# Windowed attention, linear attention with depthwise convolution, and an MLP

A Trainium2 kernel in raw Bass, and a series of changes to it. Each change is traced through the code, then its result is given.

For each of four images, held in `ximg` in turn, the kernel runs windowed softmax attention over strips, then linear attention whose context sums in `bank[6]`, then a loop over 28 blocks of 448 columns with a depthwise convolution, a projection and an MLP. In the block loop each compute engine runs its own `step_d` with several blocks in flight: the tensor engine issues `lq`, `project`, `attention_out`, `fc1` and `fc2`, the scalar engine evacuates PSUM and writes high parts, and the vector engine accumulates nine taps in `bank[5]` and writes low parts. GPSIMD makes the low parts of the hidden layer and adds the residual. Tiles indexed by `bb` alternate between two halves, and each PSUM bank is reused by several producers. Semaphores that count once per block, tap or hidden chunk order the block loop.

## The inputs

The reference program's inputs, by name, type and shape:

~~~text
x: float32 [4, 128, 112, 112]
L0_conv_ln_gamma: float32 [128]
L0_conv_ln_beta: float32 [128]
L0_conv_w_qkv: float32 [384, 128]
L0_conv_b_qkv: float32 [384]
L0_conv_w_out: float32 [128, 128]
L0_conv_b_out: float32 [128]
L1_conv_Wqkv: float32 [128, 384]
L1_conv_bqkv: float32 [384]
L1_conv_dw_w: float32 [128, 1, 3, 3]
L1_conv_dw_b: float32 [128]
L1_conv_Wproj: float32 [128, 128]
L1_conv_bproj: float32 [128]
L1_conv_bn1_g: float32 [128]
L1_conv_bn1_b: float32 [128]
L1_conv_bn1_m: float32 [128]
L1_conv_bn1_v: float32 [128]
L1_conv_alpha1: float32 [1]
L1_conv_Wfc1: float32 [128, 1024]
L1_conv_bfc1: float32 [1024]
L1_conv_Wfc2: float32 [1024, 128]
L1_conv_bfc2: float32 [128]
L1_conv_bn2_g: float32 [128]
L1_conv_bn2_b: float32 [128]
L1_conv_bn2_m: float32 [128]
L1_conv_bn2_v: float32 [128]
L1_conv_alpha2: float32 [1]
~~~

## The kernel

This version passes the check below. Parts that the changes do not touch are left out, as marked.

~~~python
from contextlib import ExitStack
import numpy as np
import concourse.bass as bass
from concourse import mybir
F32 = mybir.dt.float32
BF16 = mybir.dt.bfloat16
F32R = mybir.dt.float32r
ALU = mybir.AluOpType
ACT = mybir.ActivationFunctionType
AX = mybir.AxisListType
P = 128
NIMG, C, H, W = 4, 128, 112, 112
HW = H * W
WIN, NH, HD = 8, 8, 16
STRIP_ROWS = WIN
STRIPS = H // STRIP_ROWS
STRIP = STRIP_ROWS * W
GROUP_PAIRS = (4, 3)
GROUP_FIRST = (0, 4)
GROUPS = 2 * STRIPS
QUADS = 4
VCOLS = 2 * (HD + 1)
BLOCK_ROWS = 4
BLOCK = BLOCK_ROWS * W
BLOCKS = H // BLOCK_ROWS
CM = 1024
NF = CM // P
QUADS_D = BLOCKS // 4
SPLIT_J = (0, 1, 2, 4, 5)
NS = len(SPLIT_J)
WHOLE_J = tuple(j for j in range(NF) if j not in SPLIT_J)
FC1_BANKS = 4
FC2_LAG = 4
CTX_LAG = 2
QW = W + 2
RING = 4 * BLOCK_ROWS + 2
KV_TILES = STRIP // P
KV_CHUNKS = ((0, 2), (2, 2), (4, 2), (6, 1))
TAPS = [(dy, dx) for dy in range(3) for dx in range(3)]
NTAP = len(TAPS)
GN_EPS, LN_EPS, BN_EPS = 1e-5, 1e-5, 1e-5
VEC = ["gamma", "beta", "bq", "bk", "bout", "dwb", "bproj", "g1", "b1", "m1", "v1", "a1", "bfc2",
       "g2", "b2", "m2", "v2", "a2", "mask_lo", "mask_hi", "bv", "blq"]
NVEC = len(VEC)
WMATS = ["wq", "wk", "wv", "wout", "lwq", "lwk", "lwv", "wproj"]
CMATS = ["ident", "gmat", "cmask", "bias_lk", "bias_lv"]
def build(nc, x_d, vec_d, fc1b_d, dw_d, wm_d, cm_d, w1_d, w2_d, sel_d, out_d):
    with ExitStack() as ctx:
        def sb(name, shape, dt=F32, stack=ctx):
            return stack.enter_context(nc.sbuf_tensor(name, shape, dt))
        def sem(name):
            return ctx.enter_context(nc.semaphore(name))
        ximg = sb("ximg", [P, HW])
        vec = sb("vec", [P, NVEC])
        fc1b = sb("fc1b", [P, NF])
        dw = sb("dw", [P, 9])
        wm = sb("wm", [P, len(WMATS), P])
        cm = sb("cm", [P, len(CMATS), P])
        w1s = [sb(f"w1_{n}", [P, CM], F32R) for n in ("hi", "lo")]
        w2 = sb("w2", [P, NF, P])
        w2s = [sb(f"w2_{n}", [P, NS, P], F32R) for n in ("hi", "lo")]
        lws = [sb(f"lw_{n}", [P, 4, P], F32R) for n in ("hi", "lo")]
        ctxs = [sb(f"ctx_{n}", [P, P], F32R) for n in ("hi", "lo")]
        oring = sb("oring", [P, RING, QW])
        ident16 = sb("ident16", [P, P], BF16)
        sel16 = sb("sel16", [32, 16, P], BF16)
        neghalf = sb("neghalf", [P, 4])
        par = sb("par", [P, 16])
        gstats = sb("gstats", [P, GROUPS, 6])
        mv = sb("mv", [P, 2])
        gmv = sb("gmv", [P, 2])
        gdev = sb("gdev", [P, 2])
        gcoef = sb("gcoef", [P, 4])
        ctxm = sb("ctxm", [P, P])
        gpar = sb("gpar", [P, 2])
        vx = sb("vx", [P, 2, 8, QUADS, VCOLS])
        qbd = sb("qbd", [P, 2, 8, QUADS, 64])
        mx = sb("mx", [P, 2, 32], BF16)
        def v(name, n=1):
            k = VEC.index(name)
            return vec[:, k:k + n]
        def wmat(name):
            return wm[:, WMATS.index(name), :]
        def cmat(name):
            return cm[:, CMATS.index(name), :]
        PAR = ["bq_s", "bk_lo", "bk_hi", "s1", "B1", "cb", "s2", "B2", "r1", "r2", "K1", "K2"]
        def par_(name):
            k = PAR.index(name)
            return par[:, k:k + 1]
# ... lines 90 to 123 left out
        ql = sb("ql", [P, 2, BLOCK], F32R)
        dwh = sb("dwh", [P, BLOCK], F32R)
        dwl = sb("dwl", [P, BLOCK], F32R)
        ub = sb("ub", [P, 2, BLOCK])
# ... lines 128 to 137 left out
        bank = [ctx.enter_context(nc.psum_tensor(f"bank{n}", [P, 512], F32)) for n in range(8)]
# ... lines 139 to 193 left out
        lq_mm = sem("lq_mm")
        qh_ready = sem("qh_ready")
        ql_ready = sem("ql_ready")
        weights_hi = sem("weights_hi")
# ... lines 198 to 203 left out
        o_mm = sem("o_mm")
        o_ready = sem("o_ready")
        tap_ready = sem("tap_ready")
        dwh_ready = sem("dwh_ready")
        dwl_ready = sem("dwl_ready")
        proj_mm = sem("proj_mm")
# ... lines 210 to 223 left out
        NCONST = 8
        def windows(s, gg):
            w0, n = 2 * GROUP_FIRST[gg], 2 * GROUP_PAIRS[gg]
            a = ximg[:, bass.ds(s * STRIP, STRIP)]
            return a.rearrange("p (r w c) -> p w r c", r=WIN, w=W // WIN)[:, w0:w0 + n]
        def by_window(t, gg):
            n = 2 * GROUP_PAIRS[gg]
            return t[:, 0:64 * n].rearrange("p (w r c) -> p w r c", r=WIN, c=WIN)
        def group_loop(eng, i, step, prologue, epilogue):
            prologue(i * GROUPS)
            def strip(s, g0):
                for gg in range(2):
                    def near(k, g=g0 + gg if g0 is not None else None):
                        return g is None or 0 <= g + k < GROUPS
                    step(i * GROUPS + s * 2 + gg, s, gg, near)
# ... lines 239 to 243 left out
        def block_loop(eng, i, step):
            def four(h, b0):
                for u in range(4):
                    def near(k, b=b0 + u if b0 is not None else None):
                        return b is None or 0 <= b + k < BLOCKS
                    step(i * BLOCKS + h * 4 + u, h * 2 + u // 2, h * 4 + u, u, near)
            four(0, 0)
            with eng.Fori(1, QUADS_D - 2) as h:
                four(h, None)
            four(QUADS_D - 2, BLOCKS - 8)
            four(QUADS_D - 1, BLOCKS - 4)
        def ring_rows(u):
            return slice(1 + BLOCK_ROWS * u, 1 + BLOCK_ROWS * (u + 1))
        def ring_copies(u, prev, after):
            return ([(RING - 1, 0)] if u == 0 and prev else []) + \
                   ([(0, BLOCK_ROWS - 1)] if u == 3 and after else [])
        def hold(eng):
            eng.sem_inc(waits_passed, 1)
# ... lines 262 to 272 left out
            def store(i, b, bb, B):
                sp.wait_ge(y_ready, B + 1)
                sp.dma_start(out_d[bass.ds(i, 1), :, bass.ds(b * BLOCK, BLOCK)].rearrange("a p n -> p (a n)"),
                             yb[:, bb, :]).then_inc(y_stored[bb], 16)
# ... lines 277 to 300 left out
        def _(pool):
# ... lines 302 to 327 left out
            def prologue(G):
                ln_rstd(G, 0)
                ln_rstd(G + 1, 1)
            def residual(G, s, gg):
                pool.wait_ge(ob_ready, G + 1)
                hold(pool)
                xw = windows(s, gg)
                g.tensor_tensor(xw, xw, by_window(ob[:, gg, :], gg), ALU.add).then_inc(x1_ready, 1)
            def step(G, s, gg, near):
                if near(-2):
                    residual(G - 2, s - 1, gg)
                if near(2):
                    ln_rstd(G + 2, gg)
            def epilogue(G0):
                for gg in range(2):
                    residual(G0 + GROUPS - 2 + gg, STRIPS - 1, gg)
            with pool.Fori(0, NIMG) as i:
# ... lines 345 to 352 left out
                def residual_d(B, b, bb):
                    pool.wait_ge(wb_ready, B + 1)
                    hold(pool)
                    g.tensor_tensor(xw[:, bb, :], wb[:, bb, :], ximg[:, bass.ds(b * BLOCK, BLOCK)],
                                    ALU.add).then_inc(xw_ready, 1)
                def step_d(B, s, b, u, near):
                    if u == 0 and not near(4):
                        pool.wait_ge(tap_ready, (B + 1) * NTAP)
                        hold(pool)
                        g.memset(oring[:, 0, :], 0.0)
                        g.memset(oring[:, RING - 1, :], 0.0).then_inc(pad_ready, 1)
                    for k in range(NS):
                        pool.wait_ge(hh_ready, B * NS + k + 1)
                        g.tensor_tensor(hl[:, k, :], hf[:, k % 2, :], hh[:, k, :].bitcast(F32),
                                        ALU.subtract).then_inc(hl_ready, 1)
                    if near(1):
                        residual_d(B + 1, b + 1, (u + 1) % 2)
# ... lines 370 to 372 left out
        def _(act):
            a = nc.scalar
            act.wait_ge(consts_loaded, 16 * NCONST)
            a.activation(w1s[0][:], w1f[:], ACT.Copy)
            for k, j in enumerate(SPLIT_J):
                a.activation(w2s[0][:, k, :], w2[:, j, :], ACT.Copy)
            a.activation(lws[0][:], wm[:, WMATS.index("lwq"):WMATS.index("lwq") + 4, :], ACT.Copy)\
                .then_inc(weights_hi, 1)
            act.wait_ge(par_ready, 1)
            def xn_evac(G, gg):
                n = P * GROUP_PAIRS[gg]
                act.wait_ge(xnt_mm, G + 1)
                a.activation(xn[:, gg, 0:n], bank[5][:, 0:n], ACT.Identity, bias=v("beta"),
                             scale=v("gamma")).then_inc(xn_ready, 1)
# ... lines 387 to 408 left out
            def ot_evac(G, gg):
                n = P * GROUP_PAIRS[gg]
                act.wait_ge(ot_mm, G + 1)
                a.activation(ot[:, gg, 0:n], bank[4][:, 0:n], ACT.Identity, bias=v("bv")).then_inc(ot_ready, 1)
            def ob_evac(G, gg):
                n = P * GROUP_PAIRS[gg]
                act.wait_ge(out_mm, G + 1)
                a.activation(ob[:, gg, 0:n], bank[5][:, 0:n], ACT.Identity, bias=v("bout"))\
                    .then_inc(ob_ready, 1)
            def prologue(G):
                xn_evac(G, 0)
                qk_evac(G, 0)
                xn_evac(G + 1, 1)
            def step(G, s, gg, near):
                if near(-2):
                    act.wait_ge(lnrs_ready, G + 1)
                    ob_evac(G - 2, gg)
                if near(1):
                    qk_evac(G + 1, 1 - gg)
                exps(G, gg)
                if near(2):
                    xn_evac(G + 2, gg)
                if near(-1):
                    ot_evac(G - 1, 1 - gg)
            def epilogue(G0):
                act.wait_ge(x1_ready, G0 + GROUPS - 2)
                ob_evac(G0 + GROUPS - 2, 0)
                ot_evac(G0 + GROUPS - 1, 1)
                ob_evac(G0 + GROUPS - 1, 1)
            with act.Fori(0, NIMG) as i:
                group_loop(act, i, step, prologue, epilogue)
                def high_strip(s, sp):
                    act.wait_ge(tfull_ready, i * STRIPS + s + 1)
                    a.activation(tsth[:, sp, :], tfull[:, sp, :], ACT.Copy).then_inc(tsth_ready, 1)
                def strip_c(s):
                    for cc, (_, n) in enumerate(KV_CHUNKS):
                        K = (i * STRIPS + s) * len(KV_CHUNKS) + cc
                        act.wait_ge(kv_ready, K + 1)
                        a.activation(krel[:, cc, 0:n, :], kv[:, cc, 0:n, 0, :], ACT.Relu)\
                            .then_inc(krel_ready, 1)
                high_strip(0, 0)
                with act.Fori(0, STRIPS // 2 - 1) as h:
                    high_strip(h * 2 + 1, 1)
                    strip_c(h * 2)
                    high_strip(h * 2 + 2, 0)
                    strip_c(h * 2 + 1)
                high_strip(STRIPS - 1, 1)
                strip_c(STRIPS - 2)
                strip_c(STRIPS - 1)
                def tb_high(B, bb):
                    act.wait_ge(tf_ready, B + 1)
                    a.activation(tbh[:, bb, :], tf[:, bb, :], ACT.Copy).then_inc(tbh_ready, 1)
                def q_high(B, bb, prev=True, n=4):
                    act.wait_ge(lq_mm, B + 1)
                    if prev:
                        act.wait_ge(ql_ready, B)
                    a.activation(qf[:], bank[n][:, 0:BLOCK], ACT.Relu, bias=v("blq"))
                    a.activation(qh[:, bb, :], bank[n][:, 0:BLOCK], ACT.Relu, bias=v("blq"))\
                        .then_inc(qh_ready, 1)
                def o_read(B, u, prev=True, after=True, n=4):
                    act.wait_ge(o_mm, B + 1)
                    rows = bank[n][:, 0:BLOCK].rearrange("p (r c) -> p r c", c=W)
                    for ring, row in ring_copies(u, prev, after):
                        a.activation(oring[:, ring, 1:W + 1], rows[:, row, :], ACT.Copy)
                    a.activation(oring[:, ring_rows(u), 1:W + 1], rows, ACT.Copy).then_inc(o_ready, 1)
                def dw_high(B):
                    act.wait_ge(tap_ready, (B + 1) * NTAP)
                    a.activation(dwh[:], bank[5][:, 0:BLOCK], ACT.Copy).then_inc(dwh_ready, 1)
                def scaled_x(B, b, bb):
                    a.activation(ub[:, bb, :], ximg[:, bass.ds(b * BLOCK, BLOCK)], ACT.Identity,
                                 bias=gpar[:, 1:2], scale=gpar[:, 0:1]).then_inc(u_ready, 1)
                def t1_high(B, bb):
                    act.wait_ge(t1_ready, B + 1)
                    a.activation(t1h[:, bb, :], t1[:, bb, :], ACT.Copy).then_inc(t1h_ready, 1)
                    a.activation(wb[:, bb, :], t1[:, bb, :], ACT.Identity, bias=par_("K2"),
                                 scale=par_("s2")).then_inc(wb_ready, 1)
                def hidden(B, j):
                    H = B * NF + j
                    act.wait_ge(h_mm, H + 1)
                    if j not in SPLIT_J:
                        a.activation(hw[:, WHOLE_J.index(j), :], bank[j % FC1_BANKS][:, 0:BLOCK], ACT.Gelu,
                                     bias=fc1b[:, j:j + 1]).then_inc(hf_ready, 1)
                        return
                    k = SPLIT_J.index(j)
                    if k >= 2:
                        act.wait_ge(hl_ready, B * NS + k - 1)
                    a.activation(hf[:, k % 2, :], bank[j % FC1_BANKS][:, 0:BLOCK], ACT.Gelu,
                                 bias=fc1b[:, j:j + 1]).then_inc(hf_ready, 1)
                    act.wait_ge(hf_ready, H + 1)
                    a.activation(hh[:, k, :], hf[:, k % 2, :], ACT.Copy).then_inc(hh_ready, 1)
                def step_d(B, s, b, u, near):
                    if near(1):
                        scaled_x(B + 1, b + 1, (u + 1) % 2)
                    for j in range(NF):
                        hidden(B, j)
                        if j == 0 and near(1):
                            dw_high(B + 1)
                        if j == 1 and near(4):
                            q_high(B + 4, u % 2)
                        if j == 2 and near(5):
                            tb_high(B + 5, (u + 1) % 2)
                        if j == 6 and near(1):
                            t1_high(B + 1, (u + 1) % 2)
                    if near(4):
                        o_read(B + 4, u, after=near(5))
                B0 = i * BLOCKS
                act.wait_ge(gpar_ready, i + 1)
                tb_high(B0, 0)
                tb_high(B0 + 1, 1)
                q_high(B0, 0, prev=False, n=0)
                tb_high(B0 + 2, 0)
                q_high(B0 + 1, 1, n=1)
                for k in range(2, 4):
                    o_read(B0 + k - 2, k - 2, prev=False, n=4 + k)
                    tb_high(B0 + k + 1, (k + 1) % 2)
                    q_high(B0 + k, k % 2, n=k)
                o_read(B0 + 2, 2, n=6)
                scaled_x(B0, 0, 0)
                dw_high(B0)
                o_read(B0 + 3, 3, n=7)
                t1_high(B0, 0)
                block_loop(act, i, step_d)
        @block.vector
        def _(dve):
            d = nc.vector
            dve.wait_ge(consts_loaded, 16 * NCONST)
            d.tensor_copy(ident16[:], cmat("ident"))
            d.tensor_copy(sel16[:].rearrange("p a b -> p (a b)"), sel_f[:]).then_inc(consts_cast, 1)
            d.tensor_scalar(par_("bq_s"), v("bq"), float(HD) ** -0.5, None, ALU.mult)
            d.tensor_tensor(par_("bk_lo"), v("bk"), v("mask_lo"), ALU.mult)
            d.tensor_tensor(par_("bk_hi"), v("bk"), v("mask_hi"), ALU.mult)
            d.tensor_scalar(par_("s1"), v("v1"), BN_EPS, None, ALU.add).then_inc(par_sq, 1)
            d.tensor_scalar(par_("s2"), v("v2"), BN_EPS, None, ALU.add).then_inc(par_sq, 1)
            dve.wait_ge(ones_set, 5)
            for s in range(2):
                c = (HD + 1) * s + HD
                for b in range(2):
                    d.memset(vx[64 * s:64 * s + 64, b, :, :, c:c + 1], 1.0)
            dve.wait_ge(par_chain, 2)
            d.tensor_tensor(par_("r1"), par_("r1"), v("g1"), ALU.mult)
            d.tensor_tensor(par_("r2"), par_("r2"), v("g2"), ALU.mult).then_inc(par_chain, 1)
            dve.wait_ge(par_chain, 3)
            d.tensor_tensor(par_("B1"), v("m1"), par_("r1"), ALU.mult)
            d.tensor_tensor(par_("B2"), v("m2"), par_("r2"), ALU.mult)
            d.tensor_tensor(par_("s1"), par_("r1"), v("a1"), ALU.add)
            d.tensor_tensor(par_("s2"), par_("r2"), v("a2"), ALU.add).then_inc(par_chain, 1)
            dve.wait_ge(par_chain, 4)
            d.tensor_tensor(par_("B1"), v("b1"), par_("B1"), ALU.subtract)
            d.tensor_tensor(par_("B2"), v("b2"), par_("B2"), ALU.subtract)
            dve.wait_ge(cb_mm, 1)
            d.tensor_tensor(par_("cb"), bank[7][:, 0:1], v("bproj"), ALU.add).then_inc(par_chain, 1)
            dve.wait_ge(par_chain, 5)
            d.scalar_tensor_tensor(par_("K1"), par_("cb"), par_("s1"), par_("B1"), ALU.mult, ALU.add)
            d.scalar_tensor_tensor(par_("K2"), v("bfc2"), par_("s2"), par_("B2"), ALU.mult, ALU.add)\
# ... lines 563 to 583 left out
            def gn_apply(G, s, gg):
                d.tensor_scalar(by_window(xg[:, gg, :], gg), windows(s, gg), gcoef[:, 0:1],
                                gcoef[:, 1:2], ALU.mult, ALU.add).then_inc(xg_ready, 1)
# ... lines 587 to 614 left out
            def cast_qk(G, gg):
                n = GROUP_PAIRS[gg]
                dve.wait_ge(q_ready, G + 1)
                d.tensor_copy(q16[:, gg, 0:2 * n], qbd[:, gg, 0:2 * n])
                dve.wait_ge(k_ready, G + 1)
                d.tensor_copy(k16[:, gg, 0:2 * n], kx[:, gg, 0:2 * n]).then_inc(qk16_ready, 1)
            def maxima(G, gg):
                dve.wait_ge(smax_mm, G + 1)
                for b in range(GROUP_PAIRS[gg]):
                    m = d.tensor_reduce(mx[:, gg, 8 * b:8 * b + 8],
                                        bank[b][:].rearrange("p (e k) -> p e k", k=64), AX.X, ALU.max)
                m.then_inc(max_ready, 1)
            def mt_evac(G, gg):
                dve.wait_ge(mt_mm, G + 1)
                d.tensor_copy(mt16[:, gg, :], bank[4][0:32, 0:64].bitcast(BF16)).then_inc(mt_ready, 1)
# ... lines 630 to 647 left out
            def strip_stats(s, G):
                dve.wait_ge(x1_ready, G)
                for h in range(2):
                    src = ximg[:, bass.ds(s * STRIP + h * BLOCK, BLOCK)]
                    m = d.bn_stats(gstats[:, bass.ds(s * 2 + h, 1), :].rearrange("p a c -> p (a c)"), src)
                return m
            def step(G, s, gg, near):
# ... lines 655 to 668 left out
                if near(1):
                    v_evac(G + 1, 1 - gg)
                if gg == 1 and near(-2):
                    strip_stats(s - 1, G - 1)
            def epilogue(G0):
                normalise(G0 + GROUPS - 1, 1, 0)
                normalise(G0 + GROUPS - 1, 1, 1)
                strip_stats(STRIPS - 1, G0 + GROUPS).then_inc(gst_ready, 1)
            def loaded_stats(s):
                for h in range(2):
                    src = ximg[:, bass.ds(s * STRIP + h * BLOCK, BLOCK)]
                    m = d.bn_stats(gstats[:, bass.ds(s * 2 + h, 1), :].rearrange("p a c -> p (a c)"), src)
                return m
# ... lines 682 to 685 left out
            def image(i, next_image):
# ... lines 687 to 693 left out
                def norm_strip(s, sp, reuse=True):
                    if reuse:
                        dve.wait_ge(tstl_ready, i * STRIPS + s - 1)
                    d.tensor_scalar(tfull[:, sp, :], ximg[:, bass.ds(s * STRIP, STRIP)], gcoef[:, 0:1],
                                    gcoef[:, 1:2], ALU.mult, ALU.add).then_inc(tfull_ready, 1)
# ... lines 699 to 714 left out
                def norm_block(B, b, bb):
                    d.tensor_scalar(tf[:, bb, :], ximg[:, bass.ds(b * BLOCK, BLOCK)], gcoef[:, 0:1],
                                    gcoef[:, 1:2], ALU.mult, ALU.add).then_inc(tf_ready, 1)
                def tb_low(B, bb):
                    dve.wait_ge(tbh_ready, B + 1)
                    d.tensor_tensor(tbl[:, bb, :], tf[:, bb, :], tbh[:, bb, :].bitcast(F32), ALU.subtract)\
                        .then_inc(tbl_ready, 1)
                def q_low(B, bb):
                    dve.wait_ge(qh_ready, B + 1)
                    d.tensor_tensor(ql[:, bb, :], qf[:], qh[:, bb, :].bitcast(F32), ALU.subtract)\
                        .then_inc(ql_ready, 1)
                def taps(B, u, k0, k1, last, first=False):
                    acc = bank[5][:, 0:BLOCK].rearrange("p (r c) -> p r c", c=W)
                    for k in range(k0, k1):
                        dy, dx = TAPS[k]
                        if k == 0:
                            if not first:
                                dve.wait_ge(dwl_ready, B)
                            dve.wait_ge(o_ready, B + 1 if last else B + 2)
                            if last:
                                dve.wait_ge(pad_ready, i + 1)
                        else:
                            dve.wait_ge(tap_ready, B * NTAP + k)
                        src = oring[:, BLOCK_ROWS * u + dy:BLOCK_ROWS * (u + 1) + dy, dx:dx + W]
                        if k == 0:
                            m = d.tensor_scalar(acc, src, dw[:, k:k + 1], None, ALU.mult)
                        else:
                            m = d.scalar_tensor_tensor(acc, src, dw[:, k:k + 1], acc, ALU.mult, ALU.add)
                        m.then_inc(tap_ready, 1)
                def dw_low(B):
                    dve.wait_ge(dwh_ready, B + 1)
                    d.tensor_tensor(dwl[:], bank[5][:, 0:BLOCK], dwh[:].bitcast(F32), ALU.subtract)\
                        .then_inc(dwl_ready, 1)
                def mix(B, bb):
                    dve.wait_ge(u_ready, B + 1)
                    dve.wait_ge(proj_mm, B + 1)
                    d.scalar_tensor_tensor(t1[:, bb, :], bank[4][:, 0:BLOCK], par_("s1"), ub[:, bb, :],
                                           ALU.mult, ALU.add).then_inc(t1_ready, 1)
                def t1_low(B, bb):
                    dve.wait_ge(t1h_ready, B + 1)
                    d.tensor_tensor(t1l[:, bb, :], t1[:, bb, :], t1h[:, bb, :].bitcast(F32),
                                    ALU.subtract).then_inc(t1l_ready, 1)
                def finish(B, s, bb, reuse):
                    if reuse:
                        dve.wait_ge(y_stored[bb], (i * STRIPS + s) * 16)
                    dve.wait_ge(xw_ready, B + 1)
                    dve.wait_ge(ff_mm, B + 1)
                    d.scalar_tensor_tensor(yb[:, bb, :], bank[6 + bb][:, 0:BLOCK], par_("s2"), xw[:, bb, :],
                                           ALU.mult, ALU.add).then_inc(y_ready, 1)
                def next_stats(s, sp):
                    dve.wait_ge(x_loaded[sp], (i + 1) * (16 * STRIPS // 2) + s * 8 + (16 - 8 * sp))
                    hold(dve)
                    return loaded_stats(s)
                def step_d(B, s, b, u, near):
                    if near(-1):
                        finish(B - 1, s - (u + 1) % 2, (u + 1) % 2, near(-3))
                    if near(1):
                        dw_low(B + 1)
                    if near(5):
                        norm_block(B + 5, b + 5, (u + 1) % 2)
                    if near(2):
                        taps(B + 2, (u + 2) % 4, 0, 3, not near(3))
                    if near(4):
                        q_low(B + 4, u % 2)
                    if near(5):
                        tb_low(B + 5, (u + 1) % 2)
                    if near(2):
                        taps(B + 2, (u + 2) % 4, 3, 6, not near(3))
                    if near(1):
                        mix(B + 1, (u + 1) % 2)
                    if near(2):
                        taps(B + 2, (u + 2) % 4, 6, 8, not near(3))
                    if near(1):
                        t1_low(B + 1, (u + 1) % 2)
                    if near(2):
                        taps(B + 2, (u + 2) % 4, 8, 9, not near(3))
                    if next_image and u % 2 == 1 and near(-4):
                        next_stats(s - 2, u // 2)
                B0 = i * BLOCKS
                d.tensor_scalar(gpar[:, 0:1], gcoef[:, 0:1], par_("s1"), None, ALU.mult)
                d.scalar_tensor_tensor(gpar[:, 1:2], gcoef[:, 1:2], par_("s1"), par_("K1"), ALU.mult,
                                       ALU.add).then_inc(gpar_ready, 1)
                dve.wait_ge(tstl_ready, (i + 1) * STRIPS)
                for b in range(2):
                    norm_block(B0 + b, b, b)
                    tb_low(B0 + b, b)
                dve.wait_ge(ctx_mm, (i + 1) * (STRIPS * len(KV_CHUNKS)))
                d.tensor_tensor(ctxm[:], bank[6][:, 0:P], cmat("cmask"), ALU.mult).then_inc(ctxm_ready, 1)
                dve.wait_ge(ctxm_ready, i * 3 + 1)
                d.tensor_copy(ctxs[0][:], ctxm[:]).then_inc(ctxm_ready, 1)
                dve.wait_ge(ctxm_ready, i * 3 + 2)
                d.tensor_tensor(ctxs[1][:], ctxm[:], ctxs[0][:].bitcast(F32), ALU.subtract)\
                    .then_inc(ctxm_ready, 1)
                q_low(B0, 0)
                norm_block(B0 + 2, 2, 0)
                tb_low(B0 + 2, 0)
                q_low(B0 + 1, 1)
                norm_block(B0 + 3, 3, 1)
                tb_low(B0 + 3, 1)
                q_low(B0 + 2, 0)
                taps(B0, 0, 0, NTAP, False, first=True)
                norm_block(B0 + 4, 4, 0)
                tb_low(B0 + 4, 0)
                q_low(B0 + 3, 1)
                dw_low(B0)
                taps(B0 + 1, 1, 0, 4, False)
                mix(B0, 0)
                taps(B0 + 1, 1, 4, NTAP, False)
                t1_low(B0, 0)
                block_loop(dve, i, step_d)
                finish((i + 1) * BLOCKS - 1, STRIPS - 1, 1, True)
                if next_image:
                    next_stats(STRIPS - 2, 0)
                    next_stats(STRIPS - 1, 1).then_inc(gst_ready, 1)
            with dve.Fori(0, NIMG - 1) as i:
                image(i, True)
            image(NIMG - 1, False)
        @block.tensor
        def _(pe):
            mm = nc.tensor.matmul
            tr = nc.tensor.transpose
            pe.wait_ge(consts_loaded, 16 * NCONST)
            pe.wait_ge(consts_cast, 1)
            mm(bank[7][:, 0:1], wmat("wproj"), v("dwb"), start=True, stop=True).then_inc(cb_mm, 1)
            pe.wait_ge(weights_lo, 1)
            def group_norm(n):
                pe.wait_ge(gmv_ready, n + 1)
                mm(bank[7][:, 0:2], cmat("gmat"), mv[:], start=True, stop=True).then_inc(gmean_mm, 1)
                pe.wait_ge(gdev_ready, n + 1)
                mm(bank[7][:, 2:3], cmat("gmat"), gdev[:, 0:1], start=True, stop=True).then_inc(gvar_mm, 1)
            def ln_transpose(G, gg):
                pe.wait_ge(xg_ready, G + 1)
                for t in range(GROUP_PAIRS[gg]):
                    m = tr(bank[5][:, P * t:P * t + P], xg[:, gg, P * t:P * t + P], cmat("ident"))
                m.then_inc(xt_mm, 1)
            def ln_back(G, gg):
                pe.wait_ge(xc_ready, G + 1)
                for t in range(GROUP_PAIRS[gg]):
                    m = tr(bank[5][:, P * t:P * t + P], xc[:, gg, P * t:P * t + P], cmat("ident"))
                m.then_inc(xnt_mm, 1)
            def project_q(G, gg):
                n = P * GROUP_PAIRS[gg]
                pe.wait_ge(xn_ready, G + 1)
                mm(bank[4][:, 0:n], wmat("wq"), xn[:, gg, 0:n], start=True, stop=True).then_inc(q_mm, 1)
            def project_k(G, gg):
                n = P * GROUP_PAIRS[gg]
                mm(bank[5][:, 0:n], wmat("wk"), xn[:, gg, 0:n], start=True, stop=True).then_inc(k_mm, 1)
            def project_v(G, gg):
                for t in range(GROUP_PAIRS[gg]):
                    m = mm(bank[4][:, P * t:P * t + P], xn[:, gg, P * t:P * t + P], wmat("wv"),
                           start=True, stop=True)
                m.then_inc(v_mm, 1)
# ... lines 867 to 875 left out
            def transpose_maxima(G, gg):
                pe.wait_ge(max_ready, G + 1)
                tr(bank[4][0:32, 0:64].bitcast(BF16), mx[:, gg, :], ident16[:]).then_inc(mt_mm, 1)
# ... lines 879 to 896 left out
            def out_transpose(G, gg):
                pe.wait_ge(oh_ready, G * 2 + 2)
                for t in range(GROUP_PAIRS[gg]):
                    m = tr(bank[4][:, P * t:P * t + P], oh[:, gg, P * t:P * t + P], cmat("ident"))
                m.then_inc(ot_mm, 1)
            def out_project(G, gg):
                n = P * GROUP_PAIRS[gg]
                pe.wait_ge(ot_ready, G + 1)
                mm(bank[5][:, 0:n], wmat("wout"), ot[:, gg, 0:n], start=True, stop=True).then_inc(out_mm, 1)
# ... lines 906 to 914 left out
            def step(G, s, gg, near):
# ... lines 916 to 923 left out
                if near(1):
                    if not near(-2):
                        pe.wait_ge(v_ready, G + 1)
                    project_q(G + 1, ng)
# ... lines 928 to 957 left out
            def epilogue(G0):
                G = G0 + GROUPS - 1
# ... lines 960 to 966 left out
            with pe.Fori(0, NIMG) as i:
# ... lines 968 to 971 left out
                def lkv(s, sp, cc):
                    t0, n = KV_CHUNKS[cc]
                    for t in range(n):
                        c = slice(P * (t0 + t), P * (t0 + t) + P)
                        for k, (x, w) in enumerate(((tsth, lws[0]), (tsth, lws[1]), (tstl, lws[0]))):
                            if cc == 0 and t == 0 and k == 2:
                                pe.wait_ge(tstl_ready, i * STRIPS + s + 1)
                            m = mm(bank[2 + cc][:, 2 * P * t:2 * P * t + 2 * P], x[:, sp, c],
                                   w[:, 1:3, :].rearrange("p a b -> p (a b)"), start=(k == 0), stop=(k == 2))
                    m.then_inc(kv_mm, 1)
                def context(K, cc, first=False, last=False):
                    n = KV_CHUNKS[cc][1]
                    pe.wait_ge(krel_ready, K + 1)
                    for t in range(n):
                        m = mm(bank[6][:, 0:P], krel[:, cc, t, :], kv[:, cc, t, 1, :],
                               start=(first and t == 0), stop=(last and t == n - 1), skip_group_check=True)
                    m.then_inc(ctx_mm, 1)
                NK = len(KV_CHUNKS)
                def strip_c(s, sp, first):
                    pe.wait_ge(tsth_ready, i * STRIPS + s + 1)
                    for cc in range(NK):
                        lkv(s, sp, cc)
                        if cc >= CTX_LAG or not first:
                            context((i * STRIPS + s) * NK + cc - CTX_LAG, (cc - CTX_LAG) % NK,
                                    first=(first and cc == CTX_LAG))
                strip_c(0, 0, True)
                strip_c(1, 1, False)
                with pe.Fori(1, STRIPS // 2) as h:
                    for sp in range(2):
                        strip_c(h * 2 + sp, sp, False)
                for cc in range(NK - CTX_LAG, NK):
                    context((i + 1) * (STRIPS * NK) - NK + cc, cc, last=(cc == NK - 1))
                def split_mm(out, w, x, start=True, stop=True):
                    mm(out, w[0], x[0], start=start, stop=False)
                    mm(out, w[1], x[0], start=False, stop=False)
                    return mm(out, w[0], x[1], start=False, stop=stop)
                def lq(B, bb, n=4):
                    pe.wait_ge(tbh_ready, B + 1)
                    pe.wait_ge(tbl_ready, B + 1)
                    split_mm(bank[n][:, 0:BLOCK], [w[:, 0, :] for w in lws],
                             [tbh[:, bb, :], tbl[:, bb, :]]).then_inc(lq_mm, 1)
                def attention_out(B, bb, n=4):
                    pe.wait_ge(ql_ready, B + 1)
                    split_mm(bank[n][:, 0:BLOCK], [c[:] for c in ctxs], [qh[:, bb, :], ql[:, bb, :]])\
                        .then_inc(o_mm, 1)
                def project(B):
                    pe.wait_ge(dwl_ready, B + 1)
                    split_mm(bank[4][:, 0:BLOCK], [w[:, 3, :] for w in lws], [dwh[:], dwl[:]])\
                        .then_inc(proj_mm, 1)
                def fc1(B, bb, j):
                    if j >= FC1_BANKS:
                        pe.wait_ge(hf_ready, B * NF + j - FC1_BANKS + 1)
                    out = bank[j % FC1_BANKS][:, 0:BLOCK]
                    if j == 0:
                        pe.wait_ge(t1l_ready, B + 1)
                    split_mm(out, [x[:, P * j:P * j + P] for x in w1s], [t1h[:, bb, :], t1l[:, bb, :]])\
                        .then_inc(h_mm, 1)
                def fc2(B, bb, j):
                    out = bank[6 + bb][:, 0:BLOCK]
                    first, last = j == 0, j == NF - 1
                    if j in SPLIT_J:
                        k = SPLIT_J.index(j)
                        pe.wait_ge(hl_ready, B * NS + k + 1)
                        m = split_mm(out, [w[:, k, :] for w in w2s], [hh[:, k, :], hl[:, k, :]],
                                     start=first, stop=last)
                    else:
                        pe.wait_ge(hf_ready, B * NF + j + 1)
                        m = mm(out, w2[:, j, :], hw[:, WHOLE_J.index(j), :], start=first, stop=last)
                    if last:
                        m.then_inc(ff_mm, 1)
                def step_d(B, s, b, u, near):
                    bb = u % 2
                    for j in range(NF):
                        fc1(B, bb, j)
                        if j >= FC2_LAG:
                            fc2(B, bb, j - FC2_LAG)
                        if j == 1 and near(4):
                            pe.wait_ge(o_ready, B + 4)
                            lq(B + 4, bb)
                        if j == 5 and near(1):
                            if near(4):
                                pe.wait_ge(qh_ready, B + 5)
                            project(B + 1)
                    if near(4):
                        pe.wait_ge(t1_ready, B + 2)
                        attention_out(B + 4, bb)
                    for j in range(NF - FC2_LAG, NF):
                        fc2(B, bb, j)
                B0 = i * BLOCKS
                lq(B0, 0, n=0)
                lq(B0 + 1, 1, n=1)
                pe.wait_ge(ctxm_ready, i * 3 + 3)
                for k in range(4):
                    if k >= 2:
                        pe.wait_ge(o_ready, B0 + k - 1)
                    attention_out(B0 + k, k % 2, n=6 + k % 2)
                    if k < 2:
                        lq(B0 + k + 2, k % 2, n=k + 2)
                project(B0)
                block_loop(pe, i, step_d)
_HEAD_ORDER = np.concatenate([np.arange(HD) + HD * (j + 4 * s) for j in range(QUADS) for s in range(2)])
def _constants():
    eye = np.eye(P, dtype=np.float32)
    grp = np.arange(P) // (C // 32)
    gmat = (grp[:, None] == grp[None, :]).astype(np.float32) * np.float32(0.25)
    head = np.arange(P) // HD
    cmask = (head[:, None] == head[None, :]).astype(np.float32) * np.float32(HD ** -0.5)
    sel = np.zeros((32, 16, P), np.float32)
    for r in range(32):
        sel[r, r // 2, 64 * (r % 2):64 * (r % 2) + 64] = -1.0
    mask_lo = ((np.arange(P) // HD) % 2 == 0).astype(np.float32)
    return eye, gmat, cmask, sel, mask_lo, np.float32(1) - mask_lo
def kernel(**inputs):
    import concourse.bacc as _bacc
    from concourse.bass_utils import run_bass_kernel_spmd as _run
    a = {k: np.asarray(t) for k, t in inputs.items()}
    eye, gmat, cmask, sel, mask_lo, mask_hi = _constants()
    o = _HEAD_ORDER
    wqkv, bqkv = a["L0_conv_w_qkv"], a["L0_conv_b_qkv"]
    lw, lb = a["L1_conv_Wqkv"], a["L1_conv_bqkv"]
    col = {
        "gamma": a["L0_conv_ln_gamma"], "beta": a["L0_conv_ln_beta"], "bq": bqkv[0:C][o],
        "bk": bqkv[C:2 * C][o], "bout": a["L0_conv_b_out"], "dwb": a["L1_conv_dw_b"],
        "bproj": a["L1_conv_bproj"], "g1": a["L1_conv_bn1_g"], "b1": a["L1_conv_bn1_b"],
        "m1": a["L1_conv_bn1_m"], "v1": a["L1_conv_bn1_v"], "a1": np.broadcast_to(a["L1_conv_alpha1"], (C,)),
        "bfc2": a["L1_conv_bfc2"], "g2": a["L1_conv_bn2_g"], "b2": a["L1_conv_bn2_b"],
        "m2": a["L1_conv_bn2_m"], "v2": a["L1_conv_bn2_v"],
        "a2": np.broadcast_to(a["L1_conv_alpha2"], (C,)), "mask_lo": mask_lo, "mask_hi": mask_hi,
        "bv": bqkv[2 * C:][o], "blq": lb[0:C],
    }
    vec = np.stack([col[n] for n in VEC], axis=1)
    wmats = {
        "wq": wqkv[0:C][o].T, "wk": wqkv[C:2 * C][o].T, "wv": wqkv[2 * C:][o].T,
        "wout": a["L0_conv_w_out"][:, o].T, "lwq": lw[:, 0:C], "lwk": lw[:, C:2 * C],
        "lwv": lw[:, 2 * C:], "wproj": a["L1_conv_Wproj"],
    }
    cmats = {
        "ident": eye, "gmat": gmat, "cmask": cmask,
        "bias_lk": np.broadcast_to(lb[C:2 * C], (P, C)), "bias_lv": np.broadcast_to(lb[2 * C:], (P, C)),
    }
    arrays = {
        "x_in": a["x"].reshape(NIMG, C, HW),
        "vec_in": vec,
        "fc1b_in": a["L1_conv_bfc1"].reshape(NF, P).T,
        "dw_in": a["L1_conv_dw_w"].reshape(C, 9),
        "wm_in": np.stack([wmats[n] for n in WMATS], axis=1),
        "cm_in": np.stack([cmats[n] for n in CMATS], axis=1),
        "w1_in": a["L1_conv_Wfc1"],
        "w2_in": a["L1_conv_Wfc2"].reshape(NF, P, C).transpose(1, 0, 2),
        "sel_in": sel.reshape(32, 16 * P),
# ... lines 1122 to 1124 left out
    args = [nc.dram_tensor(k, t.shape, mybir.dt.from_np(t.dtype), kind="ExternalInput").ap()
            for k, t in arrays.items()]
    args.append(nc.dram_tensor("y_out", (NIMG, C, HW), F32, kind="ExternalOutput").ap())
# ... lines 1128 to 1131 left out
~~~

## The check

Each version is built for the chip and then run in the instruction-level simulator with its race detector on. The run must end, and the outputs must be finite and agree with the reference within bounds. A version can fail by a data race (a PSUM bank conflict among them), a semaphore race, a deadlock, NaN or inf, wrong values, a read of memory that it has not written, or a refusal by the build. The simulator fills memory that was never written with NaN and refuses most reads of bytes that still belong to an earlier tile.

## Change 1, to the kernel above

~~~diff
--- before.py
+++ after.py
@@ -499,15 +499,14 @@
                 def step_d(B, s, b, u, near):
                     if near(1):
                         scaled_x(B + 1, b + 1, (u + 1) % 2)
+                        dw_high(B + 1)
                     for j in range(NF):
                         hidden(B, j)
-                        if j == 0 and near(1):
-                            dw_high(B + 1)
                         if j == 1 and near(4):
                             q_high(B + 4, u % 2)
                         if j == 2 and near(5):
                             tb_high(B + 5, (u + 1) % 2)
-                        if j == 6 and near(1):
+                        if j == 5 and near(1):
                             t1_high(B + 1, (u + 1) % 2)
                     if near(4):
                         o_read(B + 4, u, after=near(5))
@@ -773,21 +772,19 @@
                     if near(5):
                         norm_block(B + 5, b + 5, (u + 1) % 2)
                     if near(2):
-                        taps(B + 2, (u + 2) % 4, 0, 3, not near(3))
+                        taps(B + 2, (u + 2) % 4, 0, 4, not near(3))
                     if near(4):
                         q_low(B + 4, u % 2)
                     if near(5):
                         tb_low(B + 5, (u + 1) % 2)
-                    if near(2):
-                        taps(B + 2, (u + 2) % 4, 3, 6, not near(3))
                     if near(1):
                         mix(B + 1, (u + 1) % 2)
                     if near(2):
-                        taps(B + 2, (u + 2) % 4, 6, 8, not near(3))
+                        taps(B + 2, (u + 2) % 4, 4, 6, not near(3))
                     if near(1):
                         t1_low(B + 1, (u + 1) % 2)
                     if near(2):
-                        taps(B + 2, (u + 2) % 4, 8, 9, not near(3))
+                        taps(B + 2, (u + 2) % 4, 6, 9, not near(3))
                     if next_image and u % 2 == 1 and near(-4):
                         next_stats(s - 2, u // 2)
                 B0 = i * BLOCKS
~~~

The change runs `dw_high(B + 1)` before the `hidden` loop, moves `t1_high` from `j == 6` to `j == 5`, and regroups the vector engine's taps into 0–4, 4–6 and 6–9. Two things are to be checked: whether `project(B)` has finished reading `dwh` before `dw_high(B + 1)` overwrites it, and whether `t1_high`'s wait on `t1_ready` at `j == 5` depends on nothing the scalar engine issues later.

`dw_high(B + 1)` waits for `tap_ready` at 9 * (B + 2), which the vector engine raises. An order against `project(B)` comes from the preceding `t1_high` on the scalar queue. That call waited for `t1_ready` at B + 1; `mix` for block B raises it only after `dve.wait_ge(proj_mm, B + 1)`, and the last matmul of `project(B)` raises `proj_mm`. Ahead of the first step, `t1_high(B0, 0)` plays this part. So `dwh` is free when it is overwritten, and the taps awaited belong to the vector engine's previous step or its prologue.

At `j == 5` the awaited `mix(B + 1)` needs `u_ready` from `scaled_x` at the top of the step and `proj_mm` at B + 2. On the tensor engine, reaching and running `project(B + 1)` takes, beside counts raised before this step, `hf_ready` 8B + 2, `hl_ready` 5B + 2, `qh_ready` B + 5 and `dwl_ready` B + 2. The scalar engine feeds these from `dw_high` and from `j` 0 and 1. On the vector engine, `q_low` and `tb_low` stand ahead of `mix`; they need `q_high` at `j == 1` and `tb_high` at `j == 2`. Nothing later is required, and the tap groups 4 + 2 + 3 still make nine.

Verdict: it passes the check.

Result: the version passed the check.

## Change 2, on top of change 1

~~~diff
--- before.py
+++ after.py
@@ -772,19 +772,21 @@
                     if near(5):
                         norm_block(B + 5, b + 5, (u + 1) % 2)
                     if near(2):
-                        taps(B + 2, (u + 2) % 4, 0, 4, not near(3))
+                        taps(B + 2, (u + 2) % 4, 0, 3, not near(3))
                     if near(4):
                         q_low(B + 4, u % 2)
+                    if near(2):
+                        taps(B + 2, (u + 2) % 4, 3, 5, not near(3))
+                    if near(1):
+                        mix(B + 1, (u + 1) % 2)
                     if near(5):
                         tb_low(B + 5, (u + 1) % 2)
-                    if near(1):
-                        mix(B + 1, (u + 1) % 2)
                     if near(2):
-                        taps(B + 2, (u + 2) % 4, 4, 6, not near(3))
+                        taps(B + 2, (u + 2) % 4, 5, 7, not near(3))
                     if near(1):
                         t1_low(B + 1, (u + 1) % 2)
                     if near(2):
-                        taps(B + 2, (u + 2) % 4, 6, 9, not near(3))
+                        taps(B + 2, (u + 2) % 4, 7, NTAP, not near(3))
                     if next_image and u % 2 == 1 and near(-4):
                         next_stats(s - 2, u // 2)
                 B0 = i * BLOCKS
~~~

The change moves `tb_low(B + 5)` behind `mix(B + 1)` in the vector engine's `step_d` and splits the taps at 3, 5 and 7. Two things are to be checked: whether the `proj_mm` that `mix` awaits can arrive without the `tbl_ready` increment now issued after it, and whether the four `taps` calls cover every tap once, in the order that `tap_ready` counts.

`mix(B + 1)` waits for `proj_mm` at B + 2, so for `project(B + 1)` at the tensor engine's `j == 5`. Ahead of it stands `lq(B + 4, bb)`, which waits for `tbl_ready` at B + 5. The call that raises the count to that value is `tb_low(B + 4)`, in the vector engine's previous step or, for the first step, in its prologue. The moved `tb_low(B + 5)` raises the count to B + 6, which only the next step's `lq` needs. `project` also waits for `dwl_ready` B + 2 and `qh_ready` B + 5, from `dw_low` earlier in this step and from `q_high` at the scalar engine's `j == 1`. So `mix` is released without the moved call.

The four calls cover `k` in 0–2, 3–4, 5–6 and 7–8, since `NTAP` is 9: 3 + 2 + 2 + 2 taps. Each tap past the first waits for `B * NTAP + k` and adds one, so every wait equals the count left by the tap before. Between the groups, `mix` reads `bank[4]`, and `q_low`, `tb_low` and `t1_low` read SBUF, so the sum in `bank[5]` is undisturbed.

Verdict: it passes the check.

Result: the version passed the check.

## Change 3, to the kernel above

~~~diff
--- before.py
+++ after.py
@@ -473,7 +473,7 @@
                     a.activation(oring[:, ring_rows(u), 1:W + 1], rows, ACT.Copy).then_inc(o_ready, 1)
                 def dw_high(B):
                     act.wait_ge(tap_ready, (B + 1) * NTAP)
-                    a.activation(dwh[:], bank[5][:, 0:BLOCK], ACT.Copy).then_inc(dwh_ready, 1)
+                    a.activation(dwh[:], bank[3][:, 0:BLOCK], ACT.Copy).then_inc(dwh_ready, 1)
                 def scaled_x(B, b, bb):
                     a.activation(ub[:, bb, :], ximg[:, bass.ds(b * BLOCK, BLOCK)], ACT.Identity,
                                  bias=gpar[:, 1:2], scale=gpar[:, 0:1]).then_inc(u_ready, 1)
@@ -498,6 +498,7 @@
                     a.activation(hh[:, k, :], hf[:, k % 2, :], ACT.Copy).then_inc(hh_ready, 1)
                 def step_d(B, s, b, u, near):
                     if near(1):
+                        dw_high(B + 1)
                         scaled_x(B + 1, b + 1, (u + 1) % 2)
                     for j in range(NF):
                         hidden(B, j)
~~~

The change makes `dw_high` read `bank[3]` and adds a call of `dw_high(B + 1)` ahead of `scaled_x` in the scalar engine's `step_d`, keeping the call at `j == 0`. Two things are to be checked: whether `bank[3]` holds the sum that `taps` accumulates when `dw_high` copies it to `dwh`, and whether `dwh_ready` rises exactly once per block, as `dw_low` counts it.

`taps` accumulates in `acc = bank[5][:, 0:BLOCK]`, and `dw_low` still subtracts `dwh` from `bank[5]`. `bank[3]` is where `fc1` writes at `j == 3`, so `dwh` receives foreign data. The access is also unordered. In an image's first step, the added `dw_high(B0 + 1)` is the scalar engine's first activation and waits only for `tap_ready`. The tensor engine reaches `fc1` at `j == 3` after waiting for `t1l_ready` B0 + 1, `o_ready` B0 + 4, `tbh_ready` B0 + 5 and `tbl_ready` B0 + 5. All of these trace back to scalar work issued before that `dw_high`, and with `FC1_BANKS` at 4 there is no `hf_ready` wait at 3. The matmul can write `bank[3]` while the copy reads it, the two-engine collision that the Trainium skill's page "PSUM — Partial Sum Buffer" describes.

`dwh_ready` gains one in the prologue and two in each step where `near(1)` holds, while `dw_low(B + 1)` counts one per block, so later waits pass early. That second fault begins with the call behind `scaled_x` and `hidden(B, 0)`; the bank clash begins with the step's first activation.

Verdict: it fails with a data race.

Result: the version failed with a data race.

~~~text
PsumBankConflict: PSUM bank conflict (core 0): PE WRITE(bank3) and the earlier Activation READ(bank3) both use PSUM bank 3, partitions 0-31, and nothing orders them: the earlier instruction is Activation instruction #450 and engine PE is only synchronized with Activation instructions through #448. Two engines may not access one 2048-byte PSUM bank within the same 32-partition quadrant at the same time, reads included and whether or not their bytes overlap (here partitions 0-127 on Activation and 0-127 on PE): the bank is one single-ported RAM per partition and the hardware does not arbitrate. On trn2 the NEFF runs to completion and NRT reports TRAINIUM_NC_ERROR_TYPE_PSUM_COLLISION (NRT_EXEC_COMPLETED_WITH_ERR, code 1004), a colliding read can return corrupted data and a colliding Activation or DVE write is mostly dropped; measured for every pairing of a PE write, an Activation read or write and a DVE read or write in one block, clean across quadrants and across banks. Order the two with a semaphore wait, or put them on different banks. (neuron-cc's scheduler fences such pairs, in a pass concourse does not run; Tile serializes the accesses to each PSUM bank.)
[cut]
~~~

## Change 4, on top of change 2

~~~diff
--- before.py
+++ after.py
@@ -29,7 +29,7 @@
 SPLIT_J = (0, 1, 2, 4, 5)
 NS = len(SPLIT_J)
 WHOLE_J = tuple(j for j in range(NF) if j not in SPLIT_J)
-FC1_BANKS = 4
+FC1_BANKS = 3
 FC2_LAG = 4
 CTX_LAG = 2
 QW = W + 2
~~~

The change lowers `FC1_BANKS` from 4 to 3, so `fc1` and `hidden` rotate over `bank[0]` to `bank[2]` and `fc1` waits on `hf_ready` from `j == 3`. Two things are to be checked: whether each bank's earlier `hidden` read has finished before `fc1` rewrites it, including across blocks where `j < FC1_BANKS`, and whether the tightened `hf_ready` waits form no cycle with `lq`, `project` and `t1_high`.

`fc1` and `hidden` both index `bank[j % FC1_BANKS]`, so `j` 0, 3, 6 use bank 0, `j` 1, 4, 7 bank 1, and `j` 2, 5 bank 2. From `j == 3`, `fc1` waits for `hf_ready` at 8B + j - 2, which `hidden(B, j - 3)` supplies with the very activation that reads the same bank. For `j` 0 to 2 the earlier readers are `hidden` 6, 7 and 5 of the previous block. The tensor engine ended that step with `fc2` at `j` 6 and 7, both whole chunks; the last waits for `hf_ready` at 8(B - 1) + 8, so all eight reads are over. In an image's first step the earlier readers are the prologue's `q_high` calls, which stand ahead of the `t1_high(B0, 0)` that `fc1`'s `t1l_ready` wait at `j == 0` traces back to.

`lq` stands at `j == 1`, before the first `hf_ready` wait. `project(B + 1)` follows `fc1` at 5, which needs `hidden(B, 2)`; the scalar engine reaches that after `q_high(B + 4)`, whose `lq` is already issued. `t1_high` follows `hidden(B, 5)`, which needs that same `fc1`, and its `mix` needs that `project`. `fc1` at 6 and 7 needs `hidden` 3 and 4, ahead of `t1_high`. Each of these waits points to earlier work, so no circle closes.

Verdict: it passes the check.

Result: the version passed the check.
